# A change to a kernel

A Trainium2 kernel in raw Bass. Each change is traced through the code before it is run; then its result is given, and at the end why.

## The inputs

The reference program's inputs, by name, type and shape:

~~~text
x: float32 [12500, 64]
src: int32 [212500]
dst: int32 [212500]
edge_type_4: int32 [212500]
edge_weight: float32 [212500]
L0_gnn_W: float32 [4, 64, 64]
L0_gnn_b: float32 [4, 64]
L0_gnn_w_ih: float32 [192, 64]
L0_gnn_w_hh: float32 [192, 64]
L0_gnn_b_ih: float32 [192]
L0_gnn_b_hh: float32 [192]
L1_gnn_W1a: float32 [64, 128]
L1_gnn_b1a: float32 [128]
L1_gnn_W1b: float32 [128, 128]
L1_gnn_b1b: float32 [128]
L1_gnn_W2a: float32 [128, 128]
L1_gnn_b2a: float32 [128]
L1_gnn_W2b: float32 [128, 64]
L1_gnn_b2b: float32 [64]
L2_gnn_W: float32 [64, 64]
L2_gnn_b: float32 [64]
L2_gnn_gamma: float32 [64]
L2_gnn_beta: float32 [64]
L3_gnn_W_self: float32 [64, 64]
L3_gnn_b_self: float32 [64]
L3_gnn_W_neigh: float32 [64, 64]
L3_gnn_b_neigh: float32 [64]
~~~

## The kernel

This version passes the check below. Parts that the changes do not touch are left out, as marked.

~~~python
import concourse.bass as bass
from concourse import mybir
from contextlib import ExitStack
N = 12500
H = 64
E = 212500
K = 4
HID = 128
P = 128
NT = -(-N // P)
NP = NT * P
LAST = N - (NT - 1) * P
RING = 64
GROUP = 8
BLOCK = 32
TP = -(-E // (P * RING)) * RING
FULL = E // P
TR = TP // P
ROUNDS = TP // RING
OHS = 16
STEPS = 4
GIN1, GIN2, GCN, SAGE = 4, 5, 6, 7
PASSES = 8
EPS = 1e-5
CH = 14
NCH = NT // CH
NO_NODE = 20000
def build(nc, x, src, dst, edge_type, edge_weight, g_W, g_b, g_w_ih, g_w_hh, g_b_ih, g_b_hh,
          W1a, b1a, W1b, b1b, W2a, b2a, W2b, b2b, gcn_W, gcn_b, gamma, beta,
          W_self, b_self, W_neigh, b_neigh, out):
    fp32, bf16, i32 = mybir.dt.float32, mybir.dt.bfloat16, mybir.dt.int32
    ALU, ACT, AX = mybir.AluOpType, mybir.ActivationFunctionType, mybir.AxisListType
    ds = bass.ds
    typed = [nc.dram_tensor(f"typed_table{i}", [NP * K, 3 * H], bf16) for i in range(2)]
    gin1_table = nc.dram_tensor("gin1_table", [NP, 3 * H], bf16)
    gin2_table = nc.dram_tensor("gin2_table", [NP, 3 * HID], bf16)
    gcn_table = nc.dram_tensor("gcn_table", [NP, 3 * H], bf16)
    sage_table = nc.dram_tensor("sage_table", [NP, 3 * H], bf16)
    tables = [typed[0], typed[1], typed[0], typed[1], gin1_table, gin2_table, gcn_table, sage_table]
    def width(p):
        return HID if p == GIN2 else H
    ctx = ExitStack()
    with ctx:
        def sb(name, shape, dt):
            return ctx.enter_context(nc.sbuf_tensor(name, shape, dt))
        def bank(name):
            return ctx.enter_context(nc.psum_tensor(name, [P, 512], fp32))
        def sem(name):
            return ctx.enter_context(nc.semaphore(name))
        x_all = sb("x_all", [P, NT, H], fp32)
        h_all = sb("h_all", [P, NT, H], fp32)
        big = sb("big", [P, NT * P], fp32)
        ring = sb("ring", [P, RING * 3 * H], bf16)
        onehot = sb("onehot", [P, OHS, 3 * P], bf16)
        onehot_edge = sb("onehot_edge", [P, 3 * P], bf16)
        typed_idx = sb("typed_idx", [P, TP], i32)
        src_idx = sb("src_idx", [P, TP], i32)
        dst_f = sb("dst_f", [P, TP], fp32)
        w_f = sb("w_f", [P, TP], fp32)
        idx_stage = sb("idx_stage", [P, 2, BLOCK], i32)
        zeros = sb("zeros", [P, 3 * HID], bf16)
        ones_bf = sb("ones_bf", [P, 1], bf16)
        ones_row = sb("ones_row", [1, P], fp32)
        ones_mean = sb("ones_mean", [P, P], fp32)
        eps_col = sb("eps_col", [P, 1], fp32)
        iota_row = sb("iota_row", [P, P], fp32)
        iota_col = sb("iota_col", [P, 1], fp32)
        bound_col = sb("bound_col", [P, 1], fp32)
        ident = sb("ident", [P, P], fp32)
        pick_last = sb("pick_last", [P, NT], fp32)
        mask_last = sb("mask_last", [P, 1], fp32)
        node_ids = sb("node_ids", [P, P], fp32)
        open_col = sb("open_col", [P, 1], fp32)
        first_open = sb("first_open", [1, NT + 1], i32)
        count = sb("count", [P, NT], fp32)
        inv_count = sb("inv_count", [P, NT], fp32)
        deg_rsqrt = sb("deg_rsqrt", [P, NT], fp32)
        agg_sum = sb("agg_sum", [P, HID], fp32)
        aggT = sb("aggT", [H + 1, P], fp32)
        aggT_wide = sb("aggT_wide", [P, P], fp32)
        hT_cur = sb("hT_cur", [H + 1, P], fp32)
        hT_new = sb("hT_new", [H + 1, P], fp32)
# ... lines 83 to 119 left out
        ln_sum = sb("ln_sum", [P, CH], fp32)
        w_half = sb("w_half", [P, TP], bf16)
        raw = big[:, 0:7 * TP].rearrange("p (a n) -> p a n", a=7)
        raw_i = raw.bitcast(i32)
        raw_src, raw_dst, raw_type, raw_w_e = raw_i[:, 0, :], raw_i[:, 1, :], raw_i[:, 2, :], raw[:, 3, :]
        src_lin, typed_lin, dst_lin = raw[:, 4, :], raw[:, 5, :], raw[:, 6, :]
        featT = big[0:H, :]
        gin_h = big[:, :].rearrange("p (d f) -> p d f", f=HID)
        squares = big[:, 0:NT * H]
        w_parts = big[:, NT * H:NT * H + 3 * TP].rearrange("p (a n) -> p a n", a=3)
        below = h_all[0:NT, :, :].rearrange("p d f -> p (d f)")[:, 0:TP]
        ring_stage = ring[:, 0:2 * CH * 3 * H].rearrange("p (b d f) -> p b d f", b=2, d=CH)
        ps_agg, ps_count, ps_T, ps_gates = bank("ps_agg"), bank("ps_count"), bank("ps_T"), bank("ps_gates")
        ps_typed, ps_u, ps_v, ps_T2 = bank("ps_typed"), bank("ps_u"), bank("ps_v"), bank("ps_T2")
        loaded = sem("loaded")
        pads_set = sem("pads_set")
        consts_made = sem("consts_made")
        dve_consts = sem("dve_consts")
        w_turned = sem("w_turned")
        w_copied = sem("w_copied")
        edges_linear = sem("edges_linear")
        edges_turned = sem("edges_turned")
        edges_copied = sem("edges_copied")
        last_dst = sem("last_dst")
        open_counted = sem("open_counted")
        open_turned = sem("open_turned")
        open_ready = sem("open_ready")
        idx_staged = [sem(f"idx_staged{i}") for i in range(2)]
        pool_go = sem("pool_go")
        group_landed = [sem(f"group_landed{i}") for i in range(RING // GROUP)]
        gathered = sem("gathered")
        tile_used = sem("tile_used")
        onehot_ready = sem("onehot_ready")
        agg_ready = sem("agg_ready")
        sum_ready = sem("sum_ready")
        aggT_ready = sem("aggT_ready")
        aggT_copied = sem("aggT_copied")
        hT_cur_ready = sem("hT_cur_ready")
        gates_ready = sem("gates_ready")
        sig_ready = sem("sig_ready")
        cand_ready = sem("cand_ready")
# ... lines 161 to 205 left out
        EDGE_ROWS = E // TP
        EDGE_REST = E - EDGE_ROWS * TP
        LOADS = 4 * 3 + 2 + 25
        ALL_LOADED = 16 * LOADS
        @block.sync
        def _(sp):
            sp.wait_ge(pads_set, 2)
            for a, t in ((0, src), (1, dst), (2, edge_type), (3, edge_weight)):
                to = raw[:, 3, :] if a == 3 else raw_i[:, a, :]
                for r0, r1 in ((0, 112), (112, EDGE_ROWS)):
                    sp.dma_start(to[r0:r1, :], t[r0 * TP:r1 * TP].rearrange("(p n) -> p n", n=TP)
                                 ).then_inc(loaded, 16)
                sp.dma_start(to[EDGE_ROWS:EDGE_ROWS + 1, 0:EDGE_REST],
                             t[EDGE_ROWS * TP:E].rearrange("(p n) -> p n", p=1)).then_inc(loaded, 16)
            sp.dma_start(x_all[:, 0:NT - 1, :],
                         x[0:(NT - 1) * P, :].rearrange("(d p) f -> p d f", p=P)).then_inc(loaded, 16)
            sp.dma_start(x_all[0:LAST, NT - 1, :], x[(NT - 1) * P:N, :]).then_inc(loaded, 16)
            sp.wait_ge(edges_copied, TR)
            for p in range(PASSES):
                idx = typed_idx if p < STEPS else src_idx
                def stage_block(b, half):
                    sp.dma_start(idx_stage[:, half, :], idx[:, ds(b * BLOCK, BLOCK)]
                                 ).then_inc(idx_staged[half], 16)
                def relay(i, g):
                    sp.wait_ge(group_landed[g], (i + 1 + ROUNDS * p) * 16 * GROUP)
                    sp.sem_inc(gathered, GROUP)
                stage_block(0, 0)
                stage_block(1, 1)
                half = RING // GROUP // 2
                with sp.Fori(0, ROUNDS - 1) as i:
                    for g in range(half):
                        relay(i, g)
                    stage_block(i * 2 + 2, 0)
                    for g in range(half, 2 * half):
                        relay(i, g)
                    stage_block(i * 2 + 3, 1)
                for g in range(2 * half):
                    relay(ROUNDS - 1, g)
        @block.gpsimd
        def _(pool):
            nc.gpsimd.memset(raw_i[:, 0, :], 0)
            nc.gpsimd.memset(raw_i[:, 1, :], NO_NODE)
            nc.gpsimd.memset(raw_i[:, 2, :], 0)
            nc.gpsimd.memset(raw[:, 3, :], 0.0).then_inc(pads_set, 1)
            nc.gpsimd.memset(x_all[:, NT - 1, :], 0.0).then_inc(pads_set, 1)
            nc.gpsimd.iota(iota_row[:, :], pattern=[[1, P]], base=0, channel_multiplier=0,
                           allow_small_or_imprecise_dtypes=True)
            nc.gpsimd.iota(iota_col[:, :], pattern=[[0, 1]], base=0, channel_multiplier=1,
                           allow_small_or_imprecise_dtypes=True)
            nc.gpsimd.iota(bound_col[:, :], pattern=[[0, 1]], base=P, channel_multiplier=P,
                           allow_small_or_imprecise_dtypes=True)
            nc.gpsimd.memset(zeros[:, :], 0.0)
            nc.gpsimd.memset(ones_bf[:, :], 1.0)
            nc.gpsimd.memset(ones_row[:, :], 1.0)
            nc.gpsimd.memset(ones_mean[:, :], 1.0 / N)
            nc.gpsimd.memset(eps_col[:, :], EPS)
            nc.gpsimd.memset(first_open[:, 0:1], 0)
            nc.gpsimd.memset(gate_in_w[:, 3 * H:4 * H], 0.0)
            nc.gpsimd.memset(gate_h_w[:, 2 * H:3 * H], 0.0)
            nc.gpsimd.memset(agg_sum[:, :], 0.0)
            nc.gpsimd.memset(row_new[:, :], 0.0)
            pool.drain()
            for t in (aggT, hT_cur, hT_new):
                nc.gpsimd.memset(t[H:H + 1, :], 1.0)
            pool.drain().then_inc(consts_made, 1)
            for p in range(PASSES):
                F3 = 3 * width(p)
                slots = RING * H // width(p)
                if p < SAGE:
                    pool.wait_ge(table_written, 16 * NT * (p + 1))
                else:
                    for i in range(2):
                        pool.wait_ge(sage_written[i], 16 * len(range(i, NCH, 2)))
                pool.sem_inc(pool_go, 1)
                with pool.Fori(0, ROUNDS) as i:
                    for t in range(RING):
                        if t % BLOCK == 0:
                            pool.wait_ge(idx_staged[t // BLOCK], (i + 1 + ROUNDS * p) * 16)
                            pool.sem_inc(pool_go, 1)
                        if t % GROUP == 0:
                            pool.wait_ge(tile_used, i * RING + (FULL * p + t + GROUP + RING - slots))
                            pool.sem_inc(pool_go, 1)
                        s = t % slots
                        pool.indirect_dma_start(
                            out=ring[:, s * F3:(s + 1) * F3], out_offset=None, in_=tables[p].ap(),
                            in_offset=bass.IndirectOffsetOnAxis(
                                ap=idx_stage[:, t // BLOCK, t % BLOCK:t % BLOCK + 1], axis=0)
                        ).then_inc(group_landed[t // GROUP], 16)
        @block.tensor
        def _(pe):
# ... lines 296 to 306 left out
            pe.wait_ge(edges_linear, 1)
            turn = [ps_u, ps_v]
            for j in range(TR):
                if j >= 2:
                    pe.wait_ge(edges_copied, j - 1)
                for a, t in enumerate((src_lin, typed_lin, dst_lin, raw_w_e)):
                    last = nc.tensor.transpose(turn[j % 2][:, a * P:(a + 1) * P], t[:, j * P:(j + 1) * P],
                                               ident[:, :])
                last.then_inc(edges_turned, 1)
            pe.wait_ge(edges_copied, TR)
            q = TP // 4
            for c, b in enumerate((ps_u, ps_v, ps_typed, ps_T2)):
                last = nc.tensor.matmul(b[0:NT, 0:q], pick_last[:, :], dst_f[:, c * q:(c + 1) * q],
                                        start=True, stop=True)
            last.then_inc(last_dst, 1)
            pe.wait_ge(open_counted, 1)
            nc.tensor.matmul(ps_count[0:1, 0:NT], open_col[0:NT, :], ident[0:NT, 0:NT],
                             start=True, stop=True).then_inc(open_turned, 1)
            pe.wait_ge(w_copied, 1)
            def typed_rows(p, d):
                pe.wait_ge(row_ready, NT * (p + 1) + 1 + d)
                nc.tensor.transpose(ps_T2[:, 0:P], row_new[:, :], ident[:, :]).then_inc(rowT_ready, 1)
                pe.wait_ge(rowT_copied, NT * (p + 1) + 1 + d)
                nc.tensor.matmul(ps_typed[:, 0:K * H], hT_new[:, :], typed_w[:, :],
                                 start=True, stop=True).then_inc(typed_ready, 1)
            with pe.Fori(0, NT) as d:
                typed_rows(-1, d)
            pe.wait_ge(open_ready, 1)
            for p in range(PASSES):
                F3 = 3 * width(p)
                slots = RING * H // width(p)
                parts = 3 if p == SAGE else 1
                def tile_product(onehots, t, last):
                    rows_t = ring[:, ds((t % slots) * F3, F3)]
                    for a in range(parts):
                        oh = onehots[:, a * P:(a + 1) * P] if isinstance(onehots, bass.AP) else onehots(a)
                        if p == 0:
                            nc.tensor.matmul(ps_count[:, 0:1], oh, ones_bf[:, :], start=False, stop=last)
                        ins = nc.tensor.matmul(ps_agg[:, 0:F3], oh, rows_t, start=False,
                                               stop=last and a == parts - 1)
                    return ins
                def node_tile(d):
                    lo = pe.value_load(first_open[0:1, ds(d, 1)], min_val=0, max_val=FULL)
                    hi = pe.value_load(first_open[0:1, ds(d + 1, 1)], min_val=0, max_val=FULL)
                    nc.tensor.matmul(ps_agg[:, 0:F3], zeros[:, 0:P], zeros[:, 0:F3], start=True, stop=False)
                    if p == 0:
                        nc.tensor.matmul(ps_count[:, 0:1], zeros[:, 0:P], zeros[:, 0:1], start=True, stop=False)
                    with pe.If(lo < hi):
                        with pe.Fori(lo, hi) as t:
                            pe.wait_ge(onehot_ready, t + d + (1 + (FULL + NT) * p))
                            pe.wait_ge(gathered, t + (1 + TP * p))
                            slot = (t % OHS) * 3 * P
                            flat = onehot[:, :, :].rearrange("p s n -> p (s n)")
                            tile_product(lambda a: flat[:, ds(slot + a * P, P)], t, False
                                         ).then_inc(tile_used, 1)
                    pe.wait_ge(onehot_ready, hi + d + (1 + (FULL + NT) * p))
                    pe.wait_ge(gathered, hi + (1 + TP * p))
                    tile_product(lambda a: onehot_edge[:, a * P:(a + 1) * P], hi, True).then_inc(agg_ready, 1)
                    here = NT * p + 1
                    if p == SAGE:
                        pe.wait_ge(x_cur_ready, d + 1)
                        nc.tensor.transpose(ps_T2[:, 0:P], row_new[:, :], ident[:, :]).then_inc(xT_ready, 1)
                    pe.wait_ge(sum_ready, here + d)
                    nc.tensor.transpose(ps_T[:, 0:P], agg_sum[:, :], ident[:, :]).then_inc(aggT_ready, 1)
                    if p < STEPS:
                        pe.wait_ge(hT_cur_ready, here + d)
                        nc.tensor.matmul(ps_gates[:, 0:4 * H], hT_cur[:, :], gate_h_w[:, :],
                                         start=True, stop=False)
                        pe.wait_ge(aggT_copied, here + d)
                        nc.tensor.matmul(ps_gates[:, 0:4 * H], aggT[:, :], gate_in_w[:, :],
                                         start=False, stop=True).then_inc(gates_ready, 1)
                        if p < STEPS - 1:
                            typed_rows(p, d)
                    elif p in (GIN1, GIN2):
                        base = NT * (p - GIN1) + 1
                        pe.wait_ge(aggT_copied, here + d)
                        if p == GIN1:
                            nc.tensor.matmul(ps_u[:, 0:P], w1a[:, :], aggT[0:H, :],
                                             start=True, stop=True).then_inc(u_ready, 1)
                        else:
                            nc.tensor.matmul(ps_u[:, 0:P], w2a[:, :], aggT_wide[:, :],
                                             start=True, stop=True).then_inc(u_ready, 1)
                        pe.wait_ge(u_copied, base + d)
                        O = HID if p == GIN1 else H
                        nc.tensor.matmul(ps_v[:, 0:O], uT[:, :], (w1b if p == GIN1 else w2b)[:, :],
                                         start=True, stop=False)
                        nc.tensor.matmul(ps_v[:, 0:O], ones_row[:, :], b1b_row if p == GIN1 else b2b_row,
                                         start=False, stop=True).then_inc(v_ready, 1)
                    elif p == GCN:
                        pe.wait_ge(aggT_copied, here + d)
                        nc.tensor.matmul(ps_u[:, 0:H], aggT[0:H, :], gcn_w[:, :],
                                         start=True, stop=True).then_inc(o_ready, 1)
                    else:
                        pe.wait_ge(xT_copied, d + 1)
                        nc.tensor.matmul(ps_v[:, 0:H], hT_new[0:H, :], self_wT[:, :], start=True, stop=False)
                        nc.tensor.matmul(ps_v[:, 0:H], ones_row[:, :], b_self_row, start=False, stop=False)
                        nc.tensor.matmul(ps_v[:, 0:H], ones_row[:, :], b_neigh_row, start=False, stop=True)
                        pe.wait_ge(aggT_copied, here + d)
                        nc.tensor.matmul(ps_u[:, 0:H], aggT[0:H, :], neigh_wT[:, :],
                                         start=True, stop=True).then_inc(o_ready, 1)
                if p < SAGE:
                    with pe.Fori(0, NT) as d:
# ... lines 409 to 413 left out
                if p == GCN:
                    h_flat = h_all[:, :, :].rearrange("p d f -> p (d f)")
                    for ready, data, bk, done in ((bn_masked, h_flat, ps_v, bn_mean),
                                                  (bn_squared, squares, ps_u, bn_var)):
                        pe.wait_ge(ready, 1)
                        for c in range(0, NT * H, 512):
                            n = min(512, NT * H - c)
                            last = nc.tensor.matmul(bk[:, 0:n], ones_mean[:, :], data[:, c:c + n],
                                                    start=c == 0, stop=c + 512 >= NT * H)
                        last.then_inc(done, 1)
        @block.scalar
        def _(act):
# ... lines 426 to 444 left out
            for to, frm in pieces:
                act.dma_start(to, frm).then_inc(loaded, 16)
            for to, frm in ((gcn_b_all, gcn_b), (gamma_all, gamma), (beta_all, beta)):
                act.dma_start(to[:, :], frm.rearrange("(o n) -> o n", o=1).to_broadcast([P, H])
                              ).then_inc(loaded, 16)
            assert len(pieces) + 3 + 12 + 2 == LOADS, len(pieces)
            def split_and_store(p, d, source, groups, W, table_rows):
                at = NT * (p + 1) + d
                hi, mid = stage_parts(groups, W)[0:2]
                if not (isinstance(at, int) and at == 0):
                    act.wait_ge(table_written, at * 16)
                act.activation(hi, source, ACT.Copy).then_inc(hi_ready, 1)
                act.wait_ge(rest_ready, at + 1)
                act.activation(mid, rest[:, 0:groups * W].rearrange("p (k w) -> p k w", k=groups), ACT.Copy
                               ).then_inc(mid_ready, 1)
                act.wait_ge(lo_ready, at + 1)
                act.dma_start(table_rows, stage_flat[:, 0:3 * W * groups]).then_inc(table_written, 16)
            stage_flat = stage[:, :, :].rearrange("p k n -> p (k n)")
            def stage_parts(groups, W):
                v = stage_flat[:, 0:3 * W * groups].rearrange("p (k a w) -> p k a w", k=groups, a=3)
                return [v[:, :, a, :] for a in range(3)]
            def typed_rows(p, d):
                at = NT * (p + 1) + 1
                act.wait_ge(rowT_ready, at + d)
                act.activation(hT_new[0:H, :], ps_T2[0:H, 0:P], ACT.Copy).then_inc(rowT_copied, 1)
                act.activation(featT[:, ds(d * P, P)], ps_T2[0:H, 0:P], ACT.Copy)
                act.wait_ge(typed_ready, at + d)
                to = typed[(p + 1) % 2].ap().rearrange("(n k) f -> n (k f)", k=K)[ds(d * P, P), :]
                split_and_store(p, d, ps_typed[:, 0:K * H].rearrange("p (k w) -> p k w", k=K), K, H, to)
# ... lines 474 to 477 left out
            def layernorm_root(k, d):
                act.wait_ge(var_ready, NT * k + 1 + d)
                act.activation(std[:, 0:1], moments[:, 1:2], ACT.Sqrt, bias=eps_col[:, :]).then_inc(std_ready, 1)
            for p in range(PASSES):
# ... lines 482 to 485 left out
                def node_tile(d):
                    if p < STEPS:
                        act.activation(hT_cur[0:H, :], featT[:, ds(d * P, P)], ACT.Copy
                                       ).then_inc(hT_cur_ready, 1)
                    if p == SAGE:
                        act.wait_ge(xT_ready, d + 1)
                        act.activation(hT_new[0:H, :], ps_T2[0:H, 0:P], ACT.Copy).then_inc(xT_copied, 1)
                    act.wait_ge(aggT_ready, here + d)
                    if p == GIN2:
                        act.activation(aggT_wide[:, :], ps_T[:, 0:P], ACT.Copy).then_inc(aggT_copied, 1)
                    else:
                        act.activation(aggT[0:H, :], ps_T[0:H, 0:P], ACT.Copy).then_inc(aggT_copied, 1)
                    if p < STEPS:
                        act.wait_ge(gates_ready, here + d)
                        act.activation(gates[:, :], ps_gates[:, 0:2 * H], ACT.Sigmoid).then_inc(sig_ready, 1)
                        act.wait_ge(cand_ready, here + d)
                        act.activation(cand_act[:, :], cand[:, :], ACT.Tanh).then_inc(tanh_ready, 1)
                        if p < STEPS - 1:
                            typed_rows(p, d)
                        else:
                            layernorm_root(0, d)
                            act.wait_ge(source_ready, d + 1)
                            split_and_store(p, d, row_new[:, 0:H].rearrange("p (k w) -> p k w", k=1), 1, H,
                                            gin1_table.ap()[ds(d * P, P), :])
                    elif p in (GIN1, GIN2):
                        base = NT * (p - GIN1) + 1
                        act.wait_ge(u_ready, base + d)
                        act.activation(uT[:, :], ps_u[:, 0:P], ACT.Relu,
                                       bias=(b1a_col if p == GIN1 else b2a_col)[:, :]).then_inc(u_copied, 1)
                        act.wait_ge(v_ready, base + d)
                        if p == GIN1:
                            act.activation(row_new[:, :], ps_v[:, 0:HID], ACT.Relu).then_inc(v_copied, 1)
                            act.drain()
                            split_and_store(p, d, row_new[:, :].rearrange("p (k w) -> p k w", k=1), 1, HID,
                                            gin2_table.ap()[ds(d * P, P), :])
                        else:
                            act.activation(v_row[:, :], ps_v[:, 0:H], ACT.Relu).then_inc(v_copied, 1)
                            layernorm_root(1, d)
                            act.wait_ge(source_ready, NT + 1 + d)
                            split_and_store(p, d, row_new[:, 0:H].rearrange("p (k w) -> p k w", k=1), 1, H,
                                            gcn_table.ap()[ds(d * P, P), :])
                    elif p == GCN:
                        act.wait_ge(o_biased, d + 1)
                        act.activation(h_all[:, ds(d, 1), :].rearrange("p o f -> p (o f)"), o_row[:, :], ACT.Relu
                                       ).then_inc(relu_done, 1)
                    else:
                        layernorm_root(2, d)
                        act.wait_ge(out_ready, d + 1)
                        if isinstance(d, int):
                            act.dma_start(out[d * P:N, :], out_row[0:LAST, :]).then_inc(out_written, 16)
                        else:
                            act.dma_start(out[ds(d * P, P), :], out_row[:, :]).then_inc(out_written, 16)
                        act.wait_ge(out_written, d * 16 + 16)
                if p < SAGE:
# ... lines 540 to 546 left out
                if p == GCN:
                    h_flat = h_all[:, :, :].rearrange("p d f -> p (d f)")
                    act.wait_ge(bn_centred, 1)
                    act.activation(squares, h_flat, ACT.Square).then_inc(bn_squared, 1)
                    act.wait_ge(bn_var_copied, 1)
                    act.activation(var_all[:, :], var_all[:, :], ACT.Sqrt, bias=eps_col[:, :]).then_inc(bn_std, 1)
                    for c in range(NCH):
                        hc = h_all[:, c * CH:(c + 1) * CH, :]
                        sq = squares.rearrange("p (d f) -> p d f", f=H)[:, c * CH:(c + 1) * CH, :]
                        xc = x_all[:, c * CH:(c + 1) * CH, :]
# ... lines 557 to 564 left out
                            act.wait_ge(sage_written[c % 2], 16 * (c // 2))
                        act.activation(st[:, :, 0:H], xc, ACT.Copy).then_inc(ch_hi, 1)
                        act.wait_ge(ch_rest, c + 1)
                        act.activation(st[:, :, H:2 * H], sq, ACT.Copy).then_inc(ch_mid, 1)
                        act.wait_ge(ch_lo, c + 1)
                        act.dma_start(sage_table.ap()[c * CH * P:(c + 1) * CH * P, :]
                                      .rearrange("(d p) f -> p d f", p=P), st).then_inc(sage_written[c % 2], 16)
        @block.vector
        def _(dve):
            dve.sem_inc(tile_used, RING)
            dve.wait_ge(consts_made, 1)
            v = nc.vector
            v.tensor_scalar(ident[:, :], iota_row[:, :], iota_col[:, :], None, ALU.is_equal)
            v.tensor_scalar(pick_last[:, :], iota_col[:, :].to_broadcast([P, NT]), float(P - 1), None, ALU.is_equal)
            v.tensor_scalar(mask_last[:, :], iota_col[:, :], float(LAST), None, ALU.is_lt)
            dve.drain().then_inc(dve_consts, 1)
            dve.wait_ge(loaded, ALL_LOADED)
            v.scalar_tensor_tensor(out=typed_lin, in0=raw_src, scalar=float(K), in1=raw_type, op0=ALU.mult, op1=ALU.add)
            v.tensor_copy(src_lin, raw_src)
            v.tensor_copy(dst_lin, raw_dst).then_inc(edges_linear, 1)
            dve.wait_ge(w_turned, 1)
            v.tensor_copy(typed_w[0:H, :], ps_T[0:H, 0:2 * P])
            v.tensor_copy(gate_in_w[0:H, 0:3 * H], ps_T[0:H, 2 * P:2 * P + 3 * H])
# ... lines 588 to 590 left out
            v.tensor_copy(neigh_wT[:, :], ps_gates[0:H, 3 * P:3 * P + H]).then_inc(w_copied, 1)
            turn = [ps_u, ps_v]
            for j in range(TR):
                dve.wait_ge(edges_turned, j + 1)
                for a, to in enumerate((src_idx, typed_idx, dst_f, w_f)):
                    last = v.tensor_copy(to[:, :].rearrange("e (p j) -> e j p", j=TR)[:, j, :],
                                         turn[j % 2][:, a * P:(a + 1) * P])
                last.then_inc(edges_copied, 1)
            dve.wait_ge(last_dst, 1)
            q = TP // 4
            for c, b in enumerate((ps_u, ps_v, ps_typed, ps_T2)):
                v.tensor_scalar(below[:, c * q:(c + 1) * q], b[0:NT, 0:q], bound_col[0:NT, :], None, ALU.is_lt)
            dve.drain()
            v.reduce_sum(open_col[0:NT, :], below, axis=AX.X).then_inc(open_counted, 1)
            dve.wait_ge(open_turned, 1)
            v.tensor_copy(first_open[0:1, 1:NT + 1], ps_count[0:1, 0:NT]).then_inc(open_ready, 1)
            dve.wait_ge(open_ready, 1)
            stage_flat = stage[:, :, :].rearrange("p k n -> p (k n)")
            def split(p, d, source, groups, W):
                at = NT * (p + 1) + 1
                parts = stage_flat[:, 0:3 * W * groups].rearrange("p (k a w) -> p k a w", k=groups, a=3)
                r = rest[:, 0:groups * W].rearrange("p (k w) -> p k w", k=groups)
                dve.wait_ge(hi_ready, at + d)
                v.tensor_tensor(r, source, parts[:, :, 0, :], ALU.subtract).then_inc(rest_ready, 1)
                dve.wait_ge(mid_ready, at + d)
                v.tensor_tensor(parts[:, :, 2, :], r, parts[:, :, 1, :], ALU.subtract).then_inc(lo_ready, 1)
            def typed_rows(p, d):
                split(p, d, ps_typed[:, 0:K * H].rearrange("p (k w) -> p k w", k=K), K, H)
            def tile(t, d):
                return t[:, ds(d, 1), :].rearrange("p o f -> p (o f)")
            def first_state(d):
                v.tensor_copy(row_new[:, 0:H], tile(x_all, d)).then_inc(row_ready, 1)
                v.tensor_copy(tile(h_all, d), tile(x_all, d))
                typed_rows(-1, d)
            with dve.Fori(0, NT) as d:
                first_state(d)
            def layernorm(k, d, to):
                dve.drain()
                v.bn_stats(stats6[:, :], y_row[:, :])
                dve.drain()
                v.bn_aggr(moments[:, :], stats6[:, :]).then_inc(var_ready, 1)
                dve.wait_ge(std_ready, NT * k + 1 + d)
                v.reciprocal(rstd[:, :], std[:, 0:1])
                dve.drain()
                return v.tensor_scalar(to, y_row[:, :], moments[:, 0:1], rstd[:, :], ALU.subtract, ALU.mult)
            for p in range(PASSES):
                W = width(p)
                if p == 1:
                    v.tensor_scalar(inv_count[:, :], count[:, :], 1.0, None, ALU.max)
                    v.tensor_scalar(std[:, :], count[:, :], 1.0, 1.0, ALU.add, ALU.max).then_inc(deg_ready, 1)
                    dve.drain()
                    v.reciprocal(inv_count[:, :], inv_count[:, :])
                    dve.wait_ge(deg_root, 1)
                    v.reciprocal(deg_rsqrt[:, :], deg_rsqrt[:, :])
                if p == GCN:
                    dve.drain()
                    left = w_parts[:, 2, :]
                    v.tensor_copy(left, w_f[:, :])
                    dve.drain()
                    for a in range(2):
                        v.tensor_copy(w_half[:, :], left)
                        dve.drain()
                        v.tensor_copy(w_parts[:, a, :], w_half[:, :])
                        dve.drain()
                        v.tensor_tensor(left, left, w_parts[:, a, :], ALU.subtract)
                        dve.drain()
                v.tensor_scalar(node_ids[:, :], iota_row[:, :], float(P), None, ALU.subtract)
                dve.drain()
                def make_onehot(to, t):
                    if p < SAGE:
                        return v.tensor_scalar(to(0), node_ids[:, :], dst_f[:, ds(t, 1)], None, ALU.is_equal)
                    for a in range(3):
                        last = v.tensor_scalar(to(a), node_ids[:, :], dst_f[:, ds(t, 1)],
                                               w_parts[:, a, :][:, ds(t, 1)], ALU.is_equal, ALU.mult)
                    return last
                def node_tile(d):
                    lo = dve.value_load(first_open[0:1, ds(d, 1)], min_val=0, max_val=FULL)
                    hi = dve.value_load(first_open[0:1, ds(d + 1, 1)], min_val=0, max_val=FULL)
                    v.tensor_scalar(node_ids[:, :], node_ids[:, :], float(P), None, ALU.add)
                    if p == SAGE:
                        v.tensor_copy(row_new[:, 0:H], tile(x_all, d)).then_inc(x_cur_ready, 1)
                    dve.drain()
                    flat = onehot[:, :, :].rearrange("p s n -> p (s n)")
                    with dve.If(lo < hi):
                        with dve.Fori(lo, hi) as t:
                            dve.wait_ge(tile_used, t + (FULL * p + RING - OHS + 1))
                            slot = (t % OHS) * 3 * P
                            make_onehot(lambda a: flat[:, ds(slot + a * P, P)], t).then_inc(onehot_ready, 1)
                    make_onehot(lambda a: onehot_edge[:, a * P:(a + 1) * P], hi).then_inc(onehot_ready, 1)
                    here = NT * p + 1
                    dve.wait_ge(agg_ready, here + d)
                    if p == 0:
                        v.tensor_copy(count[:, ds(d, 1)], ps_count[:, 0:1])
                    v.tensor_copy(agg_sum[:, 0:W], ps_agg[:, 2 * W:3 * W])
                    dve.drain()
                    v.tensor_tensor(agg_sum[:, 0:W], ps_agg[:, W:2 * W], agg_sum[:, 0:W], ALU.add)
                    dve.drain()
                    last = v.tensor_tensor(agg_sum[:, 0:W], ps_agg[:, 0:W], agg_sum[:, 0:W], ALU.add)
                    if p in (GIN1, GIN2):
                        dve.drain()
                        last = v.tensor_tensor(agg_sum[:, 0:W], agg_sum[:, 0:W],
                                               tile(x_all if p == GIN1 else gin_h, d), ALU.add)
                    if p == GCN:
                        dve.drain()
                        last = v.scalar_tensor_tensor(out=agg_sum[:, 0:H], in0=tile(x_all, d),
                                                      scalar=deg_rsqrt[:, ds(d, 1)], in1=agg_sum[:, 0:H],
                                                      op0=ALU.mult, op1=ALU.add)
                    last.then_inc(sum_ready, 1)
                    if p < STEPS:
                        dve.wait_ge(sig_ready, here + d)
                        v.tensor_tensor(cand[:, :], gates[:, 0:H], ps_gates[:, 3 * H:4 * H], ALU.mult)
                        dve.drain()
                        v.tensor_tensor(cand[:, :], cand[:, :], ps_gates[:, 2 * H:3 * H], ALU.add
                                        ).then_inc(cand_ready, 1)
                        dve.wait_ge(tanh_ready, here + d)
# ... lines 706 to 759 left out
                if p == GCN:
                    def fold(to, bk):
                        return v.tensor_reduce(out=to, in_=bk[:, :].rearrange("p (g c) -> p c g", g=8),
                                               axis=AX.X, op=ALU.add)
                    def over(t, n):
                        return t[:, :].rearrange("p (o f) -> p o f", o=1).to_broadcast([P, n, H])
                    def mask():
                        return v.tensor_scalar(h_all[:, NT - 1, :], h_all[:, NT - 1, :], mask_last[:, :], None,
                                               ALU.mult)
# ... lines 769 to 775 left out
                    dve.wait_ge(bn_var, 1)
                    fold(var_all[:, :], ps_u).then_inc(bn_var_copied, 1)
                    dve.wait_ge(bn_std, 1)
                    v.reciprocal(var_all[:, :], var_all[:, :])
# ... lines 780 to 782 left out
                    for c in range(NCH):
# ... lines 784 to 787 left out
                        def per_node(t):
                            return t[:, 0:CH].rearrange("p (d o) -> p d o", o=1).to_broadcast([P, CH, H])
# ... lines 790 to 798 left out
                        dve.drain()
                        v.tensor_tensor(hc, hc, per_node(ln_sum), ALU.subtract).then_inc(ch_centred, 1)
                        dve.wait_ge(ch_squared, c + 1)
                        v.reduce_sum(ln_sum[:, :], sq, axis=AX.X).then_inc(ch_var, 1)
                        dve.wait_ge(ch_std, c + 1)
                        v.reciprocal(ln_sum[:, :], std[:, 0:CH])
                        dve.drain()
                        v.tensor_tensor(xc, hc, per_node(ln_sum), ALU.mult).then_inc(ch_done, 1)
                        dve.wait_ge(ch_hi, c + 1)
                        v.tensor_tensor(sq, xc, st[:, :, 0:H], ALU.subtract).then_inc(ch_rest, 1)
                        dve.wait_ge(ch_mid, c + 1)
                        v.tensor_tensor(st[:, :, 2 * H:3 * H], sq, st[:, :, H:2 * H], ALU.subtract
                                        ).then_inc(ch_lo, 1)
_INS = ['x', 'src', 'dst', 'edge_type_4', 'edge_weight', 'L0_gnn_W', 'L0_gnn_b', 'L0_gnn_w_ih', 'L0_gnn_w_hh',
# ... lines 813 to 815 left out
def kernel(**inputs):
# ... lines 817 to 822 left out
    for name in _INS:
        a = _np.ascontiguousarray(inputs[name])
        arrays[f"in_{name}"] = a
        args.append(nc.dram_tensor(f"in_{name}", a.shape, _mybir.dt.from_np(a.dtype), kind="ExternalInput").ap())
    out = nc.dram_tensor("out_0", (N, H), _mybir.dt.float32, kind="ExternalOutput").ap()
# ... lines 828 to 831 left out
~~~

## The check

Each version is built for the chip and then run in the instruction-level simulator with its race detector on. The run must end, and the outputs must be finite and agree with the reference within bounds. A version can fail by a data race, a semaphore race, a deadlock, NaN or inf, wrong values, a read of memory that it has not written, or a refusal by the build. The simulator fills memory that was never written with NaN and refuses most reads of bytes that still belong to an earlier tile.

## Change 1, to the kernel above

~~~diff
--- before.py
+++ after.py
@@ -14,10 +14,11 @@
 GROUP = 8
 BLOCK = 32
 TP = -(-E // (P * RING)) * RING
-FULL = E // P
+B = 4
+FULL = E // (P * B)
 TR = TP // P
 ROUNDS = TP // RING
-OHS = 16
+OHS = 12
 STEPS = 4
 GIN1, GIN2, GCN, SAGE = 4, 5, 6, 7
 PASSES = 8
@@ -51,8 +52,8 @@
         h_all = sb("h_all", [P, NT, H], fp32)
         big = sb("big", [P, NT * P], fp32)
         ring = sb("ring", [P, RING * 3 * H], bf16)
-        onehot = sb("onehot", [P, OHS, 3 * P], bf16)
-        onehot_edge = sb("onehot_edge", [P, 3 * P], bf16)
+        onehot = sb("onehot", [P, OHS * B * P], bf16)
+        onehot_edge = sb("onehot_edge", [P, 3 * B * P], bf16)
         typed_idx = sb("typed_idx", [P, TP], i32)
         src_idx = sb("src_idx", [P, TP], i32)
         dst_f = sb("dst_f", [P, TP], fp32)
@@ -70,6 +71,9 @@
         pick_last = sb("pick_last", [P, NT], fp32)
         mask_last = sb("mask_last", [P, 1], fp32)
         node_ids = sb("node_ids", [P, P], fp32)
+        iota_bf = sb("iota_bf", [P, P], bf16)
+        tile_base = sb("tile_base", [P, 1], fp32)
+        dst_rel = sb("dst_rel", [P, B], fp32)
         open_col = sb("open_col", [P, 1], fp32)
         first_open = sb("first_open", [1, NT + 1], i32)
         count = sb("count", [P, NT], fp32)
@@ -127,7 +131,7 @@
         gin_h = big[:, :].rearrange("p (d f) -> p d f", f=HID)
         squares = big[:, 0:NT * H]
         w_parts = big[:, NT * H:NT * H + 3 * TP].rearrange("p (a n) -> p a n", a=3)
-        below = h_all[0:NT, :, :].rearrange("p d f -> p (d f)")[:, 0:TP]
+        below = h_all[0:NT, :, :].rearrange("p d f -> p (d f)")[:, 0:TP // B]
         ring_stage = ring[:, 0:2 * CH * 3 * H].rearrange("p (b d f) -> p b d f", b=2, d=CH)
         ps_agg, ps_count, ps_T, ps_gates = bank("ps_agg"), bank("ps_count"), bank("ps_T"), bank("ps_gates")
         ps_typed, ps_u, ps_v, ps_T2 = bank("ps_typed"), bank("ps_u"), bank("ps_v"), bank("ps_T2")
@@ -148,7 +152,7 @@
         pool_go = sem("pool_go")
         group_landed = [sem(f"group_landed{i}") for i in range(RING // GROUP)]
         gathered = sem("gathered")
-        tile_used = sem("tile_used")
+        batch_used = sem("batch_used")
         onehot_ready = sem("onehot_ready")
         agg_ready = sem("agg_ready")
         sum_ready = sem("sum_ready")
@@ -228,7 +232,7 @@
                                  ).then_inc(idx_staged[half], 16)
                 def relay(i, g):
                     sp.wait_ge(group_landed[g], (i + 1 + ROUNDS * p) * 16 * GROUP)
-                    sp.sem_inc(gathered, GROUP)
+                    sp.sem_inc(gathered, GROUP // B)
                 stage_block(0, 0)
                 stage_block(1, 1)
                 half = RING // GROUP // 2
@@ -283,7 +287,8 @@
                             pool.wait_ge(idx_staged[t // BLOCK], (i + 1 + ROUNDS * p) * 16)
                             pool.sem_inc(pool_go, 1)
                         if t % GROUP == 0:
-                            pool.wait_ge(tile_used, i * RING + (FULL * p + t + GROUP + RING - slots))
+                            pool.wait_ge(batch_used, i * (RING // B)
+                                         + (FULL * p + (t + GROUP + RING - slots) // B))
                             pool.sem_inc(pool_go, 1)
                         s = t % slots
                         pool.indirect_dma_start(
@@ -314,11 +319,9 @@
                                                ident[:, :])
                 last.then_inc(edges_turned, 1)
             pe.wait_ge(edges_copied, TR)
-            q = TP // 4
-            for c, b in enumerate((ps_u, ps_v, ps_typed, ps_T2)):
-                last = nc.tensor.matmul(b[0:NT, 0:q], pick_last[:, :], dst_f[:, c * q:(c + 1) * q],
-                                        start=True, stop=True)
-            last.then_inc(last_dst, 1)
+            nc.tensor.matmul(ps_typed[0:NT, 0:TP // B], pick_last[:, :],
+                             dst_f[:, :].rearrange("e (g b) -> e b g", b=B)[:, B - 1, :],
+                             start=True, stop=True).then_inc(last_dst, 1)
             pe.wait_ge(open_counted, 1)
             nc.tensor.matmul(ps_count[0:1, 0:NT], open_col[0:NT, :], ident[0:NT, 0:NT],
                              start=True, stop=True).then_inc(open_turned, 1)
@@ -336,14 +339,15 @@
                 F3 = 3 * width(p)
                 slots = RING * H // width(p)
                 parts = 3 if p == SAGE else 1
-                def tile_product(onehots, t, last):
-                    rows_t = ring[:, ds((t % slots) * F3, F3)]
-                    for a in range(parts):
-                        oh = onehots[:, a * P:(a + 1) * P] if isinstance(onehots, bass.AP) else onehots(a)
+                oh_slots = OHS // parts
+                def batch_product(onehots, g, last):
+                    row0 = (g % (slots // B)) * (B * F3)
+                    for k in range(parts * B):
+                        end = last and k == parts * B - 1
                         if p == 0:
-                            nc.tensor.matmul(ps_count[:, 0:1], oh, ones_bf[:, :], start=False, stop=last)
-                        ins = nc.tensor.matmul(ps_agg[:, 0:F3], oh, rows_t, start=False,
-                                               stop=last and a == parts - 1)
+                            nc.tensor.matmul(ps_count[:, 0:1], onehots(k), ones_bf[:, :], start=False, stop=end)
+                        ins = nc.tensor.matmul(ps_agg[:, 0:F3], onehots(k), ring[:, ds(row0 + (k % B) * F3, F3)],
+                                               start=False, stop=end)
                     return ins
                 def node_tile(d):
                     lo = pe.value_load(first_open[0:1, ds(d, 1)], min_val=0, max_val=FULL)
@@ -352,16 +356,15 @@
                     if p == 0:
                         nc.tensor.matmul(ps_count[:, 0:1], zeros[:, 0:P], zeros[:, 0:1], start=True, stop=False)
                     with pe.If(lo < hi):
-                        with pe.Fori(lo, hi) as t:
-                            pe.wait_ge(onehot_ready, t + d + (1 + (FULL + NT) * p))
-                            pe.wait_ge(gathered, t + (1 + TP * p))
-                            slot = (t % OHS) * 3 * P
-                            flat = onehot[:, :, :].rearrange("p s n -> p (s n)")
-                            tile_product(lambda a: flat[:, ds(slot + a * P, P)], t, False
-                                         ).then_inc(tile_used, 1)
+                        with pe.Fori(lo, hi) as g:
+                            pe.wait_ge(onehot_ready, g + d + (1 + (FULL + NT) * p))
+                            pe.wait_ge(gathered, g + (1 + TP // B * p))
+                            slot = (g % oh_slots) * (parts * B * P)
+                            batch_product(lambda k: onehot[:, ds(slot + k * P, P)], g, False
+                                          ).then_inc(batch_used, 1)
                     pe.wait_ge(onehot_ready, hi + d + (1 + (FULL + NT) * p))
-                    pe.wait_ge(gathered, hi + (1 + TP * p))
-                    tile_product(lambda a: onehot_edge[:, a * P:(a + 1) * P], hi, True).then_inc(agg_ready, 1)
+                    pe.wait_ge(gathered, hi + (1 + TP // B * p))
+                    batch_product(lambda k: onehot_edge[:, k * P:(k + 1) * P], hi, True).then_inc(agg_ready, 1)
                     here = NT * p + 1
                     if p == SAGE:
                         pe.wait_ge(x_cur_ready, d + 1)
@@ -571,10 +574,11 @@
                                       .rearrange("(d p) f -> p d f", p=P), st).then_inc(sage_written[c % 2], 16)
         @block.vector
         def _(dve):
-            dve.sem_inc(tile_used, RING)
+            dve.sem_inc(batch_used, RING)
             dve.wait_ge(consts_made, 1)
             v = nc.vector
             v.tensor_scalar(ident[:, :], iota_row[:, :], iota_col[:, :], None, ALU.is_equal)
+            v.tensor_copy(iota_bf[:, :], iota_row[:, :])
             v.tensor_scalar(pick_last[:, :], iota_col[:, :].to_broadcast([P, NT]), float(P - 1), None, ALU.is_equal)
             v.tensor_scalar(mask_last[:, :], iota_col[:, :], float(LAST), None, ALU.is_lt)
             dve.drain().then_inc(dve_consts, 1)
@@ -597,9 +601,7 @@
                                          turn[j % 2][:, a * P:(a + 1) * P])
                 last.then_inc(edges_copied, 1)
             dve.wait_ge(last_dst, 1)
-            q = TP // 4
-            for c, b in enumerate((ps_u, ps_v, ps_typed, ps_T2)):
-                v.tensor_scalar(below[:, c * q:(c + 1) * q], b[0:NT, 0:q], bound_col[0:NT, :], None, ALU.is_lt)
+            v.tensor_scalar(below, ps_typed[0:NT, 0:TP // B], bound_col[0:NT, :], None, ALU.is_lt)
             dve.drain()
             v.reduce_sum(open_col[0:NT, :], below, axis=AX.X).then_inc(open_counted, 1)
             dve.wait_ge(open_turned, 1)
@@ -655,28 +657,40 @@
                         v.tensor_tensor(left, left, w_parts[:, a, :], ALU.subtract)
                         dve.drain()
                 v.tensor_scalar(node_ids[:, :], iota_row[:, :], float(P), None, ALU.subtract)
+                v.memset(tile_base[:, :], -float(P))
                 dve.drain()
-                def make_onehot(to, t):
+                parts = 3 if p == SAGE else 1
+                oh_slots = OHS // parts
+                def make_onehots(to, g):
                     if p < SAGE:
-                        return v.tensor_scalar(to(0), node_ids[:, :], dst_f[:, ds(t, 1)], None, ALU.is_equal)
-                    for a in range(3):
-                        last = v.tensor_scalar(to(a), node_ids[:, :], dst_f[:, ds(t, 1)],
-                                               w_parts[:, a, :][:, ds(t, 1)], ALU.is_equal, ALU.mult)
+                        return v.tensor_tensor(to(0, B).rearrange("p (b n) -> p b n", b=B),
+                                               node_ids[:, :].rearrange("p (o n) -> p o n", o=1).to_broadcast([P, B, P]),
+                                               dst_f[:, ds(g * B, B)].rearrange("p (b o) -> p b o", o=1
+                                                                                ).to_broadcast([P, B, P]),
+                                               ALU.is_equal)
+                    v.tensor_scalar(dst_rel[:, :], dst_f[:, ds(g * B, B)], tile_base[:, :], None, ALU.subtract)
+                    dve.drain()
+                    for k in range(parts * B):
+                        last = v.tensor_scalar(to(k, 1), iota_bf[:, :], dst_rel[:, k % B:k % B + 1],
+                                               w_parts[:, k // B, :][:, ds(g * B + k % B, 1)],
+                                               ALU.is_equal, ALU.mult)
                     return last
                 def node_tile(d):
                     lo = dve.value_load(first_open[0:1, ds(d, 1)], min_val=0, max_val=FULL)
                     hi = dve.value_load(first_open[0:1, ds(d + 1, 1)], min_val=0, max_val=FULL)
-                    v.tensor_scalar(node_ids[:, :], node_ids[:, :], float(P), None, ALU.add)
                     if p == SAGE:
+                        v.tensor_scalar(tile_base[:, :], tile_base[:, :], float(P), None, ALU.add)
                         v.tensor_copy(row_new[:, 0:H], tile(x_all, d)).then_inc(x_cur_ready, 1)
-                    dve.drain()
-                    flat = onehot[:, :, :].rearrange("p s n -> p (s n)")
+                    else:
+                        v.tensor_scalar(node_ids[:, :], node_ids[:, :], float(P), None, ALU.add)
+                    dve.drain()
                     with dve.If(lo < hi):
-                        with dve.Fori(lo, hi) as t:
-                            dve.wait_ge(tile_used, t + (FULL * p + RING - OHS + 1))
-                            slot = (t % OHS) * 3 * P
-                            make_onehot(lambda a: flat[:, ds(slot + a * P, P)], t).then_inc(onehot_ready, 1)
-                    make_onehot(lambda a: onehot_edge[:, a * P:(a + 1) * P], hi).then_inc(onehot_ready, 1)
+                        with dve.Fori(lo, hi) as g:
+                            dve.wait_ge(batch_used, g + (FULL * p + RING // B - oh_slots + 1))
+                            slot = (g % oh_slots) * (parts * B * P)
+                            make_onehots(lambda k, n: onehot[:, ds(slot + k * P, n * P)], g
+                                         ).then_inc(onehot_ready, 1)
+                    make_onehots(lambda k, n: onehot_edge[:, k * P:(k + n) * P], hi).then_inc(onehot_ready, 1)
                     here = NT * p + 1
                     dve.wait_ge(agg_ready, here + d)
                     if p == 0:
~~~

### Trace

1. Hunks in order.
 - Constants: B=4, FULL becomes E//512, OHS goes 16→12.
 - `onehot` is flat [P, OHS*B*P]; `onehot_edge` is four times wider.
 - New `iota_bf`, `tile_base`, `dst_rel`.
 - `below` narrows to TP//B columns.
 - `tile_used` becomes `batch_used`.
 - SP relay adds GROUP//B to `gathered`.
 - Pool's ring wait is restated in batches.
 - PE makes one `last_dst` matmul into `ps_typed` instead of four; `batch_product` replaces `tile_product`.
 - DVE: the opening `sem_inc` is renamed, `iota_bf` is copied, `below` takes one instruction, and `make_onehots` makes a batch at a time with new waits.

2. Constants. TP = 26*64 = 1664 and ROUNDS = 26. E/512 = 415.04, so FULL = 415 and TP//B = 416. The last batch is number 415. It holds the remaining 20 edges and pads whose dst is 20000.

3. Space. `onehot` was 16*384*2 = 12288 bytes and is 12*512*2 = 12288. `onehot_edge` grows from 768 to 3072 bytes; the three new buffers add 256+4+16. Growth is about 2.6 KB per partition. Lines 83 to 119 hold other buffers and are left out, so no total can be formed.

4. `first_open`. The moving operand `dst_f[:, :].rearrange("e (g b) -> e b g", b=B)[:, B - 1, :]` takes columns 3, 7, ..., 1663, which is 416 elements with step 4. The output is 416 fp32 = 1664 bytes, inside one 2 KiB bank. `pick_last` selects partition 127, so each value is a batch's last dst. Batch 415 gives 20000, above every bound (the largest is 98*128 = 12544), so the last count is 415 = FULL, within `max_val=FULL`. DVE reads `ps_typed[0:NT, 0:TP // B]` after `last_dst`. The count closes.

5. SP. Each group of 8 tiles adds 2. One round gives 16 and one pass 416 = TP//B. PE waits for `g + (1 + TP // B * p)`: for g=0, p=0 it needs 1, and the first group gives 2. For hi=415 it needs 416, the whole pass. This closes.

6. `onehot_ready`. DVE adds one per full batch and one per node tile, so FULL+NT per pass. PE waits for `g + d + (1 + (FULL + NT) * p)`, which matches. The increment sits on the last instruction of a batch.

7. DVE operands. `tensor_tensor` takes `node_ids` broadcast over b and `dst_f` broadcast over n, both fp32 in SBUF, writing bf16 [P, 4, 128]; k is the column within the batch, and PE reads `slot + k * P` in that order. In SAGE, `dst_rel` is dst minus `tile_base`, with `dve.drain()` before its columns serve as scalars. `tile_base` is -128 before the loop and gets +128 per node tile, with a drain. `iota_bf` holds 0 to 127, exact in bf16, and is written before the drain at `dve_consts`. DVE's k // B picks the weight part and PE's k % B agrees with the tile, and `oh_slots` is 4, so 4*12*128 = 6144 columns fit. Every new buffer has a writer.

8. Ring addressing. `row0 = (g % (slots // B)) * (B * F3)`: for slots=64 it takes 16 batch positions, for GIN2 slots=32 and 8 positions. Pool's `s = t % slots` gives the same bytes.

9. Is the ring wait equivalent in units of batches? Pool: `pool.wait_ge(batch_used, i * (RING // B) + (FULL * p + (t + GROUP + RING - slots) // B))`. For p=0, i=1, t=0 the target is 16+2 = 18. Tiles 64 to 71 then overwrite batches 0 and 1, so two batches must have been used, and the starting credit that makes 18 mean "two used" is 16. DVE's `RING // B - oh_slots + 1` likewise presumes a credit of 16.

10. The credit itself: `dve.sem_inc(batch_used, RING)`. It gives 64. Before the change a unit was a tile and RING = 64 was correct; now it is 48 batches too many. With no batch used, Pool's target at i=1, t=0 is 18 ≤ 64, and at i=3, t=56 it is 48+16 = 64, also met. Four rounds can be issued into a one-round ring without PE.

11. Does another line hold Pool back? Per half it waits for `idx_staged`, which comes from SP. SP issues `stage_block(i * 2 + 2, 0)` after `relay(i, g)`, and the relay waits on `group_landed` only, the DMA's own completion. No PE increment appears in that chain. `table_written` (in SAGE, `sage_written` instead) is tested once per pass, before the rounds. So the round 1 gather into ring position 0 and PE's matmul reading batch 0 there are ordered by nothing. After the extra credit is spent, Pool still requires only that batches 48 too old be used, so the hazard lasts through the pass.

12. Can PE be quick enough to hide it? PE reads batch 0 only after `gathered`, and per node tile waits on DVE, ACT and the table stores of the chain, while Pool keeps issuing. Even where timing happens to favour PE, no semaphore states the order, so a race detector has an unordered write and read. If the overwrite lands first, PE also multiplies rows of a later batch.

13. The one-hot slots. DVE needs `g + 5` for p < SAGE against 64. Within one node tile this permits passing 12 slots, but `dve.wait_ge(agg_ready, here + d)` brings DVE back to PE after each node tile, and E/512 over 98 tiles is about 4.2 batches per tile, so 12 slots are rarely passed. In SAGE `oh_slots` = 4 and the target is `g + 13`. A node tile with five full batches would rewrite slot g % 4 unheld. That is a second, later race.

14. Could the excess credit hang anything? A larger semaphore only makes waits pass earlier, and the targets never exceed what is given. No deadlock follows.

15. Weighing. The arithmetic of batches, shapes and counts closes, and no printed operand looks illegal. The fault is the unscaled credit `dve.sem_inc(batch_used, RING)`, met from pass 0, round 1, with Pool's DMA writes to `ring` against PE's reads. It is present on every schedule as a missing order; wrong values would be its consequence and rank behind it. The forecast is a data race on `ring`.

Verdict before the run: it fails with a data race (chance of passing: 3 in 100).

### Result

The version failed with a data race.

~~~text
RaceCondition: Single-core race (core 0)
WRITE(ring) without proper synchronization with prior op READ(ring) which is PE instruction #262, but this WRITE is only synchronized with PE instructions through #258. The current op is SDMA packets on SWDGE queue 0 (qPoolDynamic) engines 0,1,2,3,4,5,6,7,8,9,10,11,12,13,14,15 (#64 on engine 0).
Prior Instruction I-2736 :  PE Matmult out=[dt.float32@ps_agg_set:[[512, 128], [1, 192]]] in=[dt.bfloat16@ring_set:R[PE_tmp_2734][[12288, 128], [1, 192]], dt.bfloat16@onehot_set:R[PE_tmp_2725][[6144, 128], [1, 128]]] start_tensor_calc=False stop_tensor_calc=False tile_size=(128, 128) tile_position=(0, 0) 
Current Instruction I-650 :  PL DMACopy out=[dt.bfloat16@ring_set:[[12288, 128], [1, 192]]] in=[dt.bfloat16@typed_table0_set:[[192, 50176], [1, 192]], dt.int32@idx_stage_set:[[64, 128], [1, 1]], R[Pool_last_index_648]] queue=qPoolDynamic mode=Copy oob_is_err=True cce_op=AluOpType.bypass single_packet=False ant_dge_precooked=False  update:S[group_landed0]+=16
~~~

## Trying a fix

Step 10 found it: `dve.sem_inc(batch_used, RING)` grants 64 batches where the ring holds 16. Hence the SDMA write to `ring` updating `group_landed0` is synchronized with PE only through #258, while the read is #262. The credit must be `RING // B`; both waits already presume it.

~~~diff
--- before.py
+++ after.py
@@ -575,5 +575,5 @@
         @block.vector
         def _(dve):
-            dve.sem_inc(batch_used, RING)
+            dve.sem_inc(batch_used, RING // B)
             dve.wait_ge(consts_made, 1)
             v = nc.vector
~~~

With 16 credits, Pool's target 18 means two batches used, and SAGE's `g + 13` protects four one-hot slots. The tighter credit could deadlock, but Pool's largest pass target is 416 plus 415 per earlier pass, against 431 given, and GIN2 starts at 10. Last-batch reads are covered by the table waits between passes. The remaining risk is a later fault the race hid, such as reuse of `dst_rel` in SAGE; a pass is expected. Chance of passing: 86 in 100.

The patched version failed with a data race.

~~~text
RaceCondition: Single-core race (core 0)
WRITE(dst_rel) without proper synchronization with prior op READ(dst_rel) which is DVE instruction #12210, but this WRITE is only synchronized with DVE instructions through #12201.
Prior Instruction I-5948 : DVE TensorScalarPtr out=[dt.bfloat16@onehot_set:R[DVE_tmp_5946][[6144, 128], [1, 128]]] in=[dt.bfloat16@iota_bf_set:[[128, 128], [1, 128]], dt.float32@dst_rel_set:[[4, 128], [1, 1]], dt.float32@big_set:R[DVE_tmp_5953][[12544, 128], [1, 1]]] op0=AluOpType.is_equal reverse0=False op1=AluOpType.mult reverse1=False apply_transpose=False is_tensor_scalar_addr=False is_scalar_tensor_tensor=False is_tensor_tensor_scan=False negate_second_output=False 
[cut]
~~~

### A second try, on top of the first

The `ring` race is gone, so the first cause held; a second race it hid now shows, in SAGE. The write of `dst_rel` is ordered after DVE only through #12201, while the read is DVE #12210. `make_onehots` drains after writing `dst_rel`, then twelve products read its columns as pointer scalars. The next call, for another batch or `onehot_edge`, overwrites `dst_rel` at once. Counting the write as #12201 and the products from #12202, #12210 is k=8, the last reader of column 0; the drain stands before it. Step 7 weighed only write before read. `dve.wait_ge(batch_used, ...)` covers an older slot. A repair must finish these reads before the rewrite; a drain inside `make_onehots` covers both callers. The message's end is cut.

~~~diff
--- before.py
+++ after.py
@@ -669,4 +669,5 @@
                                                                                 ).to_broadcast([P, B, P]),
                                                ALU.is_equal)
+                    dve.drain()
                     v.tensor_scalar(dst_rel[:, :], dst_f[:, ds(g * B, B)], tile_base[:, :], None, ALU.subtract)
                     dve.drain()
~~~

The added drain puts all twelve earlier reads of `dst_rel` before its next write, whether a full batch or the edge batch follows. `tile_base` already has the drain after its reader, and `iota_bf` is not rewritten. No semaphore count or buffer size changes, so no new deadlock or space fault arises. What remains is a later SAGE fault or a value error not yet reached; a pass is likely. Chance of passing: 90 in 100.

The patched version passed the check.

The last run confirms that both races are gone and the check passes; the patched version was not run on a chip. The scaled credit cures the `ring` race. The drain, tested only with it, cures the `dst_rel` race, but repeats `node_tile`'s drain at each tile's first call; alternating `dst_rel` buffers would be another mend, which was not run. The first try's "largest pass target is 416" is false for GIN2: 424, still below 431.

## Why change 1 failed

The first rule comes from the code's counts: a starting credit is in the unit of its waits and no larger than the free room that the targets presume. In the passing kernel that unit was a tile, so RING was right, and no other wait held Pool behind PE inside a pass.

The second comes from the runs after the two tries: for the check, being on one engine did not order a write of `dst_rel` behind earlier reads of it as a pointer scalar; a drain between them did. Neither run shows a chip overwriting `dst_rel` too early. Before the change there was no `dst_rel`. The scalars came straight from `dst_f` and `w_parts`, which the printed SAGE loop does not rewrite, and `node_ids` changed once per node tile, after the `agg_ready` wait.

The Trainium skill's architecture page calls unsynchronised concurrent access to the same memory a real hazard, so with the first fault a chip could multiply the wrong rows.

The trace in hindsight. The forecast was right about the first failure. Steps 9 to 11 decided it, and they hold.

Step 7 checked only the drain after the `dst_rel` write and overlooked that the next SAGE batch rewrites `dst_rel` behind earlier reads with no drain between. The run after the first try showed that this absence alone fails the check, with the credit already right. Step 13's second race, slot reuse in SAGE, is not in the patched version: with credit 16 and target g + 13, g = 3 is the last batch free, which makes four slots. Step 3 could form no space total because of left-out lines; the build settled it.

To carry over. When a change makes a semaphore count in another unit, such as batches instead of tiles, rescale its starting credit along with the increments and wait targets, then test whether the first overwriting wait can pass with no batch used. For a new scratch buffer rewritten per batch, check the order from the last read to the next write as well as from write to read.
